# A change to a kernel

A Trainium2 kernel in raw Bass. Each change is traced through the code before it is run; then its result is given, and at the end why.

## The kernel

This version passes the check below. Parts that the changes do not touch are left out, as marked.

~~~python
from contextlib import ExitStack
import concourse.bass as bass
from concourse import mybir
F32 = mybir.dt.float32
F16 = mybir.dt.float16
I32 = mybir.dt.int32
U32 = mybir.dt.uint32
ALU = mybir.AluOpType
ACT = mybir.ActivationFunctionType
AX = mybir.AxisListType
RMAX = bass.bass_isa.ReduceOp.max
P = 128
EPS = 1e-5
EXPONENT_AT = 23
def build(nc, x, src, dst, w1l, w1r, b1, w2l, w2r, b2, router_w, ew1, eb1, ew2, eb2, out):
    N, D = x.shape
    E = src.shape[0]
# ... lines 18 to 36 stand in the diff
    MAX_TILES = (TOPK * N) // P + NE
    MIN_TILES = (TOPK * N) // P
    YS_TILES = MAX_TILES + 1
# ... lines 40 to 46 stand in the diff
        def sem(name):
            return ctx.enter_context(nc.semaphore(name))
        bank = [ctx.enter_context(nc.psum_tensor(f"bank{i}", [P, 512], F32)) for i in range(4, 8)]
        counts_ps = ctx.enter_context(nc.psum_tensor("counts_ps", [P, 4, 512], F32))
# ... lines 51 to 54 left out
        xs_dram = nc.dram_tensor("xs_dram", (NE * REGION, D), F32, kind="Internal").ap()
# ... lines 56 to 94 stand in the diff
            n = 1
            for d in shape:
                n *= d
            a = adj_flat[0:parts, used[0]:used[0] + 2 * n].bitcast(dt)
            used[0] += 2 * n
            assert used[0] <= NT * AC - AC
            return a.rearrange("p (a b) -> p a b", b=shape[1]) if len(shape) == 2 else a
        dchunk = early([CHUNK], I32, NCH)
        dchunk_f = early([CHUNK], F32, NCH)
        dnext = early([2], I32, NCH)
# ... lines 105 to 138 stand in the diff
            a = flat[:, used[0]:used[0] + 2 * n].bitcast(dt)
            used[0] += 2 * n
            if len(shape) == 2:
                a = a.rearrange("p (a b) -> p a b", b=shape[1])
            if len(shape) == 3:
                a = a.rearrange("p (a b c) -> p a b c", b=shape[1], c=shape[2])
            return a
# ... lines 146 to 163 left out
        posm = later([TOPK, NE], F32)
        slot_f = later([TOPK], F32)
# ... lines 166 to 172 stand in the diff
            assert moe_used[0] <= NT * AC
# ... lines 174 to 212 left out
        names = ["edges_in", "x_in", "w_in", "consts", "iota", "first_ge", "firsts", "chunk_ix", "chunk_in", "start_ix",
                 "run_in", "keys", "keys_tr", "keys_in", "onehot", "counted", "adj_in", "wsq", "wnorm", "wsum", "wroot",
                 "scaled", "var_in", "rstd_in", "normed", "nrm_tr", "nrm_t_in", "projected", "hi_in", "yz_in", "z_out",
# ... lines 216 to 222 stand in the diff
        y2_in = [sem(f"y2_in{c}") for c in range(NQ)]
        chain = sem("dve_chain")
        xe_in = [sem(f"xe_in{h}") for h in range(2)]
# ... lines 226 to 229 left out
        block = ctx.enter_context(nc.Block())
# ... lines 231 to 236 stand in the diff
        def _(sp):
            sp.dma_start(dchunk, chunks).then_inc(S["edges_in"], 16)
            sp.dma_start(dnext[0:NCH - 1, 0:1], chunks[1:NCH, 0:1]).then_inc(S["edges_in"], 16)
            sp.dma_start(xt[:, :], x[0:P, :]).then_inc(S["x_in"], 16)
            for to, (l, r) in ((w, (w1l, w1r)), (w2_early, (w2l, w2r))):
                sp.dma_start(to[:, :, 0:D], l.rearrange("(k p) n -> p k n", p=P)).then_inc(S["w_in"], 16)
                sp.dma_start(to[:, :, D:2 * D], r.rearrange("(k p) n -> p k n", p=P)).then_inc(S["w_in"], 16)
            for b, v in ((b1b, b1), (b2b, b2)):
                sp.dma_start(b[:, :], v.rearrange("(a n) -> a n", a=1).to_broadcast((P, D))).then_inc(S["w_in"], 16)
            with sp.Fori(0, NT - 2) as t:
# ... lines 247 to 249 left out
                sp.dma_start(tile_rows(z1_dram, t), zt[:, :]).then_inc(S["z_out"], 16)
            sp.wait_ge(S["pad_ok"], 1)
            sp.dma_start(xt[0:LAST, :], x[(NT - 1) * P:N, :]).then_inc(S["x_in"], 16)
            for t in range(NT - 2, NT):
                sp.wait_ge(S["yz_in"], t + 1)
                sp.dma_start(z1_dram[t * P:(t + 1) * P, :], zt[:, :]).then_inc(S["z_out"], 16)
# ... lines 256 to 265 stand in the diff
            sp.dma_start(w[:, :, D:2 * D], w2r.rearrange("(k p) n -> p k n", p=P)).then_inc(S["w_in"], 16)
            sp.wait_ge(S["z_out"], 16 * NT)
            sp.dma_start(zi[:, :], z1_dram[0:P, :]).then_inc(S["z_in"], 16)
            with sp.Fori(0, NT - 1) as t:
                sp.wait_ge(S["h_in"], t + 1)
                sp.dma_start(zi[:, :], tile_rows(z1_dram, t + 1)).then_inc(S["z_in"], 16)
                sp.wait_ge(S["yz_in"], t + 1 + NT)
                sp.dma_start(tile_rows(z2_dram, t), zt[:, :]).then_inc(S["y2_out"], 16)
# ... lines 274 to 317 left out
            pairs = sp.value_load(npair_i[0:1, 0:1], min_val=MIN_PAIRS, max_val=(MAX_TILES + 1) // 2)
# ... lines 319 to 345 left out
        @block.gpsimd
# ... lines 347 to 361 stand in the diff
            for k in range(NG):
# ... lines 363 to 366 left out
            with pool.Fori(0, NT) as t:
                pool.wait_ge(S["var_in"], t + 1)
                g.tensor_tensor(stat[:, 8:9], stat[:, 9:10], stat[:, 10:11], ALU.pow).then_inc(S["rstd_in"], 1)
# ... lines 370 to 381 left out
                pool.sem_inc(S["pool_held"], 1)
# ... lines 383 to 395 left out
            pairs = pool.value_load(npair_i[0:1, 0:1], min_val=MIN_PAIRS, max_val=(MAX_TILES + 1) // 2)
# ... lines 397 to 402 left out
            def gather(t, s):
                pool.wait_ge(S["gix_in"], t + 1)
                pool.sem_inc(S["pool_held"], 1)
# ... lines 406 to 409 left out
            gather(0, 0)
# ... lines 411 to 445 stand in the diff
            count = [0]
            base = [0]
            def link(ins):
                count[0] += 1
# ... lines 450 to 455 stand in the diff
            dve.wait_ge(S["edges_in"], 32)
# ... lines 457 to 470 stand in the diff
            for q, a in zip(wsq, (w[:, :, :], w2_early)):
                v.tensor_tensor(q, a, a, ALU.mult).then_inc(S["wsq"], 1)
            dve.wait_ge(S["chunk_in"], 16 * NG)
            for k in range(NG):
# ... lines 475 to 481 stand in the diff
            v.tensor_reduce(scl[:, 0:1], bank[3][:, 0:D], AX.X, ALU.max)
            v.tensor_reduce(scl[:, 1:3], bank[3][:, :].rearrange("p (s n) -> p s n", s=2), AX.X, ALU.add)
            v.tensor_reduce(scl[:, 3:4], bank[1][:, 0:D], AX.X, ALU.max)
            v.tensor_reduce(scl[:, 4:5], b1sq, AX.X, ALU.add).then_inc(S["wsum"], 1)
# ... lines 486 to 496 left out
            dve.wait_ge(S["run_in"], 32 * NG)
# ... lines 498 to 503 left out
            link(v.scalar_tensor_tensor(key_f, blk_i, float(WD), rel, ALU.mult, ALU.add))
# ... lines 505 to 517 stand in the diff
                link(v.bn_stats(stat[:, 0:6], xt[:, :]))
                dve.sem_inc(S["held"], 1)
                link(v.bn_aggr(stat[:, 6:8], stat[:, 0:6]))
                v.tensor_scalar(stat[:, 9:10], stat[:, 7:8], EPS, None, ALU.add).then_inc(S["var_in"], 1)
# ... lines 522 to 527 left out
            def split_y(t, out_, bias, scale):
                dve.wait_ge(S["hi_in"], t + 1)
                v.scalar_tensor_tensor(out_[0], bank[1][:, 0:D], scale, out_[1], ALU.mult, ALU.subtract)
                v.tensor_tensor(zt[:, :], bank[1][:, D:2 * D], bias, ALU.add).then_inc(S["yz_in"], 1)
# ... lines 532 to 534 left out
            s1 = scl_i[:, 8:9].bitcast(F32)
# ... lines 536 to 555 stand in the diff
                base[0] = (t - 1) * per
# ... lines 557 to 559 left out
            count[0] += per * (NT - 3)
# ... lines 561 to 573 stand in the diff
                def then(ins, at=0):
                    n[0] += 1
                    ins.then_inc(S["all_keys"], 1)
# ... lines 577 to 583 stand in the diff
                v.tensor_copy(edge_dst, edge_i).then_inc(S["all_free"], 1)
                dve.wait_ge(S["all_in"], 32)
# ... lines 586 to 589 left out
                with dve.Fori(0, NW) as wi:
                    at, before = wi * 5, n[0]
# ... lines 592 to 599 left out
                    dve.sem_inc(S["held"], 1)
                    with dve.Fori(0, STEPS // 2) as i:
                        for q in range(2):
# ... lines 603 to 622 stand in the diff
                    dve.wait_ge(S["z_out"], 16 * NT)
# ... lines 624 to 643 stand in the diff
            link(v.tensor_scalar(base_e, iota_e, float(REGION), None, ALU.mult))
            link(v.tensor_scalar(rdeg[:, :], rdeg[:, :], i2, None, ALU.mult))
            def x2_and_norm(t, s, first=False, alone=False):
# ... lines 647 to 654 stand in the diff
                link(v.bn_stats(stat[:, 0:6], zt[:, :]))
                dve.sem_inc(S["held"], 1)
                link(v.bn_aggr(stat[:, 6:8], stat[:, 0:6]))
                v.tensor_scalar(stat[:, 9:10], stat[:, 7:8], EPS, None, ALU.add).then_inc(S["var_in"], 1)
# ... lines 659 to 670 left out
                dve.sem_inc(S["held"], 1)
# ... lines 672 to 753 left out
            v.tensor_scalar(npair_i[:, 0:1], npair_i[:, 1:2], 1, None, ALU.logical_shift_right).then_inc(S["table"], 1)
# ... lines 755 to 764 left out
            pairs = dve.value_load(npair_i[0:1, 0:1], min_val=MIN_PAIRS, max_val=(MAX_TILES + 1) // 2)
# ... lines 766 to 815 left out
        def _(pe):
            te = nc.tensor
# ... lines 818 to 825 stand in the diff
                for k in range(KD):
                    last = te.matmul(b[:, :], ones[:, :], q[:, k, :], start=(k == 0), stop=(k == KD - 1))
# ... lines 828 to 839 stand in the diff
                last.then_inc(S["nrm_tr"], 1)
            def project(t):
                pe.wait_ge(S["nrm_t_in"], t + 1)
                pe.wait_ge(S["yz_in"], t)
                for k in range(KD):
# ... lines 845 to 865 stand in the diff
                                last = te.matmul(bank[1][:, :], nrm_t[:, k * P:(k + 1) * P], w[:, k, :],
                                                 start=(k == 0), stop=(k == KD - 1))
                            last.then_inc(S["projected"], 1)
# ... lines 869 to 920 stand in the diff
            project(2 * NT - 1)
            def route(t, s, step, rows=P):
                if step == 0:
                    pe.wait_ge(S["normed"], t + 1 + NT)
                    pe.wait_ge(S["nrm_t_in"], t + 2 * NT)
                    for k in range(KD):
                        last = te.transpose(bank[0][:, k * P:(k + 1) * P], tok[s][:, k * P:(k + 1) * P], ident[:, :])
                    last.then_inc(S["nrm_tr"], 1)
                if step == 1:
                    pe.wait_ge(S["nrm_t_in"], t + 1 + 2 * NT)
                    for k in range(KD):
                        last = te.matmul(bank[1][:, 0:NE], nrm_t[:, k * P:(k + 1) * P], rw_t[:, k, :],
                                         start=(k == 0), stop=(k == KD - 1))
                    last.then_inc(S["logits"], 1)
                if step == 2:
                    pe.wait_ge(S["masks"], t + 1)
                    te.matmul(bank[3][:, 0:NE], tri[0:rows, :], both[0:rows, :], start=True, stop=True)
                    te.matmul(bank[3][:, NE:2 * NE], ones[0:rows, :], both[0:rows, :], start=True, stop=True
                              ).then_inc(S["prefix"], 1)
# ... lines 940 to 956 stand in the diff
            pe.wait_ge(S["rw_in"], 16 * KD)
            pe.wait_ge(S["iota"], 6)
# ... lines 959 to 972 left out
            pairs = pe.value_load(npair_i[0:1, 0:1], min_val=MIN_PAIRS, max_val=(MAX_TILES + 1) // 2)
# ... lines 974 to 998 left out
        def _(act):
            a = nc.scalar
# ... lines 1001 to 1006 stand in the diff
                a.activation(nrm_t[:, :], bank[0][:, 0:D], func).then_inc(S["nrm_t_in"], 1)
# ... lines 1008 to 1031 stand in the diff
                with act.Fori(0, NW) as wi:
# ... lines 1033 to 1036 left out
                act.wait_ge(S["all_kept"], NW + 1)
                act.sem_inc(S["all_done"], 1)
            def phase2(t, first=False):
                turn(t + NT, ACT.Relu)
                if not first:
                    act.wait_ge(S["y2_out"], 32 * t)
                high(t + NT, yo[:, D:2 * D], scl_i[:, 9:10].bitcast(F32))
# ... lines 1044 to 1046 left out
            def phase3(t):
                act.wait_ge(S["nrm_tr"], t + 1 + 2 * NT)
# ... lines 1049 to 1055 stand in the diff
            pairs = act.value_load(npair_i[0:1, 0:1], min_val=MIN_PAIRS, max_val=(MAX_TILES + 1) // 2)
            def turn_rows():
                for h in range(2):
                    a.activation(xe_t[h], counts_ps[:, h, 0:D], ACT.Copy).then_inc(S["xe_t_in"], 1)
            act.wait_ge(S["xe_tr"], 1)
# ... lines 1061 to 1088 left out
~~~

## The check

Each version is built for the chip and then run in the instruction-level simulator with its race detector on. The run must end, and the outputs must be finite and agree with the reference within bounds. A version can fail by a data race, a semaphore race, a deadlock, NaN or inf, wrong values, a read of memory that it has not written, or a refusal by the build. The simulator fills memory that was never written with NaN and refuses most reads of bytes that still belong to an earlier tile. The race detector takes semaphore waits and drains, with what follows from them, as order. Queue order serves between TensorE's matmuls and transposes, except in the row-tile case below; on another engine it does not order a compute instruction's write after an earlier compute instruction's read, whatever the distance. It also counts as data races, when nothing orders them, two engines on one PSUM bank and 32-partition quadrant, reads included; two matmuls from different row tiles of one tiling mode into one bank and quadrant; and two Pool instructions in which different Q7 cores both read or both write the same 16 partitions, the cores being counted from each operand's start partition. A wait on an engine's compute instruction covers its earlier compute instructions. Most reads of SBUF or PSUM bytes last written under another tensor's name are refused, padding included.

## Change 1, to the kernel above

~~~diff
--- before.py
+++ after.py
@@ -18,19 +18,22 @@
     KD = D // P
     NT = -(-N // P)
     LAST = N - (NT - 1) * P
-    WD = 12
+    WD = 4
     KEYS = NT * WD
-    WPG = 88
-    NG = 3
-    NW = NG * WPG
-    NPAIR = NW // 2
-    RUN = 250
-    JE = RUN // 2
-    PAIRS_PER_TILE = 4
-    CHUNK = 400
+    GW = 8
+    HALF = 4
+    TILE_GROUPS = P // (GW * WD)
+    NW = -(-N // (GW * WD)) * GW
+    NGROUP = NW // GW
+    WPP = 112
+    NG = NW // WPP
+    RUN = 125
+    FIRSTS = 4
+    CHUNK = FIRSTS * RUN
     NCH = E // CHUNK
+    ALL_COLS = 400
+    ALL_ROWS = E // ALL_COLS
     AC = NT * P
-    YW = 2 * D + 2
     NE = router_w.shape[0]
     TOPK = 2
     REGION = N + P + (-(N + P)) % 16
@@ -40,7 +43,8 @@
     SPARE = YS_TILES - MIN_TILES
     MIN_PAIRS = (TOPK * N) // P // 2
     NTAB = MAX_TILES + 5
-    assert NCH <= P and NCH * CHUNK == E and NW * WD >= N and KEYS <= 512 and NW * WD <= AC
+    assert NCH <= P and NCH * CHUNK == E and ALL_ROWS <= P and ALL_ROWS * ALL_COLS == E
+    assert NW == NG * WPP and N <= NW * WD <= AC and KEYS <= P and GW == 2 * HALF and HALF * P == 512
     with ExitStack() as ctx:
         def sb(name, shape, dt):
             return ctx.enter_context(nc.sbuf_tensor(name, shape, dt))
@@ -56,39 +60,45 @@
         ys_dram = nc.dram_tensor("ys_dram", ((YS_TILES + SPARE) * P, D), F32, kind="Internal").ap()
         ys_rows = ys_dram[0:YS_TILES * P, :]
         adj = sb("adj", [P, NT, AC], F16)
-        y = sb("y", [P, NT, YW], F16)
+        y = sb("y", [P, NT, 2 * D], F16)
         w = sb("w", [P, KD, 2 * D], F32)
         b1b = sb("b1b", [P, D], F32)
         b2b = sb("b2b", [P, D], F32)
         ident = sb("ident", [P, P], F32)
         ones = sb("ones", [P, P], F32)
-        iota_h = sb("iota_h", [P, KEYS], F16)
-        oh_src = sb("oh_src", [P, 2, 4, P], F16)
-        oh_key = sb("oh_key", [P, 2, 4, KEYS], F16)
-        key_t = sb("key_t", [P, 2, NW], F32)
-        lo_t = sb("lo_t", [P, 2, NW], F32)
+        one_h = sb("one_h", [P, 1], F16)
+        iota_4 = sb("iota_4", [P, P, HALF], F16)
+        onehots = sb("onehots", [P, 2 * GW * (P + KEYS)], F16)
+        oh_src = onehots[:, 0:2 * GW * P].rearrange("p (s c) -> p s c", s=2)
+        oh_key = onehots[:, 2 * GW * P:].rearrange("p (s c) -> p s c", s=2)
+        key_t = sb("key_t", [P, 2 * ALL_COLS], F16)
+        lo_t = sb("lo_t", [P, 2 * ALL_COLS], F16)
         rows = sb("rows", [P, 4 * D], F32)
         xt, nrm, nrm_t, zi = (rows[:, k * D:(k + 1) * D] for k in range(4))
         zt = sb("zt", [P, D], F32)
         yo = sb("yo", [P, 2 * D], F16)
         stat = sb("stat", [P, 16], F32)
         rdeg = sb("rdeg", [P, NT], F32)
+        rdeg1 = sb("rdeg1", [P, NT], F32)
         scl = sb("scl", [P, 16], F32)
         scl_i = sb("scl_i", [P, 16], I32)
-        flag = sb("flag", [P, 8], F32)
-        flag_all = sb("flag_all", [P, 8], F32)
+        flag = sb("flag", [P, 16], F32)
+        flag_all = sb("flag_all", [P, 16], F32)
         flag_i = sb("flag_i", [P, 2], I32)
-        edge_i = rows[0:NCH, 0:CHUNK].bitcast(I32)
-        edge_lo = rows[0:NCH, 2 * D:2 * D + CHUNK]
-        edge_dst = key_t[0:NCH, :, :].rearrange("p a b -> p (a b)")[:, 0:CHUNK]
-        edge_blk = lo_t[0:NCH, :, :].rearrange("p a b -> p (a b)")[:, 0:CHUNK]
+        edge_i = rows[0:ALL_ROWS, 0:ALL_COLS].bitcast(I32)
+        edge_lo = rows[0:ALL_ROWS, 2 * D:2 * D + ALL_COLS]
+        edge_dst = key_t[0:ALL_ROWS, :].bitcast(F32)
+        edge_blk = lo_t[0:ALL_ROWS, :].bitcast(F32)
         w_flat = w[:, :, :].rearrange("p k n -> p (k n)")
-        edge_key = w_flat[0:NCH, 0:CHUNK]
-        edge_rel = w_flat[0:NCH, CHUNK:2 * CHUNK]
-        zero_h = yo[0:NCH, 0:P]
-        window_at = stat[0:NCH, 15:16]
+        edge_key = w_flat[0:ALL_ROWS, 0:ALL_COLS]
+        edge_rel = w_flat[0:ALL_ROWS, ALL_COLS:2 * ALL_COLS]
+        zero_h = yo[0:ALL_ROWS, 0:P]
+        window_at = stat[0:ALL_ROWS, 15:16]
         STEP = 4
-        STEPS = CHUNK // STEP
+        STEPS = ALL_COLS // STEP
+        all_src = oh_src[0:ALL_ROWS, :, 0:STEP * P].rearrange("p s (c k) -> p s c k", c=STEP)
+        all_key = oh_key[0:ALL_ROWS, :, 0:STEP * KEYS].rearrange("p s (c k) -> p s c k", c=STEP)
+        all_iota = iota_4[0:ALL_ROWS, :, 0:1].rearrange("p k a -> p (k a)")
         used = [0]
         adj_flat = adj[:, :, :].rearrange("p b c -> p (b c)")
         def early(shape, dt, parts=P):
@@ -105,34 +115,34 @@
         dnext_f = early([2], F32, NCH)
         falls = early([CHUNK], F32, NCH)
         wstart = early([NW], I32, NCH)
-        below = early([NW], F32, NCH)
-        wlo_i = early([4], I32, WPG)
-        wlo = early([4], F32, WPG)
-        row_f = early([NG], F32, WPG)
-        row_u = early([NG], U32, WPG)
-        crow = early([NG, CHUNK], I32, WPG)
-        cless = early([NG, CHUNK], F32, WPG)
-        start_f = early([NG], F32, WPG)
-        start_u = early([NG], U32, WPG)
-        cnt_f = early([NG], F32, WPG)
-        run_d = early([NG, RUN], I32, WPG)
-        run_s = early([NG, RUN], I32, WPG)
-        rel = early([NG, RUN], F32, WPG)
-        valid = early([NG, RUN], F32, WPG)
-        inside = early([NG, RUN], F32, WPG)
-        blk_i = early([NG, RUN], I32, WPG)
-        lo_i = early([NG, RUN], I32, WPG)
-        key_f = early([NG, RUN], F32, WPG)
-        key1 = early([NG, RUN], F32, WPG)
-        lo1 = early([NG, RUN], F32, WPG)
-        last_in = early([NG], F32, WPG)
-        not_end = early([NG], F32, WPG)
+        below = early([FIRSTS, NW], F32, NCH)
+        wlo_i = early([NG], I32, WPP)
+        wlo = early([NG], F32, WPP)
+        row_f = early([NG], F32, WPP)
+        row_u = early([NG], U32, WPP)
+        crow = early([NG, RUN], I32, WPP)
+        cless = early([NG, RUN], F32, WPP)
+        start_f = early([NG], F32, WPP)
+        start_u = early([NG], U32, WPP)
+        cnt_f = early([NG], F32, WPP)
+        run_d = early([NG, RUN], I32, WPP)
+        run_s = early([NG, RUN], I32, WPP)
+        rel = early([NG, RUN], F32, WPP)
+        valid = early([NG, RUN], F32, WPP)
+        inside = early([NG, RUN], F32, WPP)
+        blk_i = early([NG, RUN], I32, WPP)
+        lo_i = early([NG, RUN], I32, WPP)
+        key_f = early([NG, RUN], F32, WPP)
+        key1 = early([NG, RUN], F32, WPP)
+        lo1 = early([NG, RUN], F32, WPP)
+        last_in = early([NG], F32, WPP)
+        not_end = early([NG], F32, WPP)
+        deg_eq = early([NT * P // WD, WD], F16, RUN)
         b1sq = early([D], F32)
         w2_early = early([KD, 2 * D], F32)
         wsq = [early([KD, 2 * D], F32) for _ in range(2)]
-        oh_flat = oh_key[:, :, :, :].rearrange("p a b c -> p (a b c)")
         oh_used = [0]
-        def later(shape, dt, flat=oh_flat, used=oh_used):
+        def later(shape, dt, flat=onehots, used=oh_used):
             n = 1
             for d in shape:
                 n *= d
@@ -166,7 +176,7 @@
         slot_u = [later([TOPK], U32) for _ in range(2)]
         coef = later([NT, TOPK], F32)
         slots = later([NT, TOPK], U32)
-        assert oh_used[0] <= 2 * 4 * KEYS
+        assert oh_used[0] <= 2 * GW * (P + KEYS)
         moe_used = [0]
         def expert(shape, dt):
             a = later(shape, dt, adj_flat, moe_used)
@@ -216,7 +226,7 @@
                  "agg", "z_in", "h_in", "y2_out", "x2_in", "out_sem", "pad_ok", "flag_in", "flag_all",
                  "tri_in", "rw_in", "u_ready", "u_out", "logits", "top", "expd", "masks", "prefix", "slots", "scattered",
                  "flag_out", "all_in", "all_free", "all_keys", "all_onehot", "all_counted", "all_open", "all_window", "all_kept",
-                 "all_done", "held", "pool_held", "table", "padded", "zeros", "ew_in", "xe_in", "xe_tr", "xe_t_in", "hid", "hb_in", "ge_in", "ge_tr",
+                 "all_done", "deg_eq", "deg_counted", "pe_step", "held", "pool_held", "table", "padded", "zeros", "ew_in", "xe_in", "xe_tr", "xe_t_in", "hid", "hb_in", "ge_in", "ge_tr",
                  "ge_t_in", "ye_ps", "ye_in", "ye_out", "gix_in", "yg_in", "ug_in", "og_in", "og_out"]
         S = {n: sem(n) for n in names}
         NQ = 5
@@ -231,6 +241,7 @@
         runs_src = src[0:E].rearrange("(p c) -> p c", c=RUN)
         runs_dst = dst[0:E].rearrange("(p c) -> p c", c=RUN)
         chunks = dst.rearrange("(p c) -> p c", c=CHUNK)
+        runs_of_dst = dst.rearrange("(p c) -> p c", c=RUN)
         def tile_rows(ap, t):
             return ap[bass.ds(t * P, P), :]
         @block.sync
@@ -256,10 +267,10 @@
             sp.wait_ge(S["flag_out"], 1)
             with sp.If(sp.value_load(flag_i[0:1, 0:1], min_val=0, max_val=1) == 1):
                 sp.wait_ge(S["projected"], NT)
-                sp.wait_ge(S["adj_in"], NPAIR)
-                sp.dma_start(edge_i, chunks).then_inc(S["all_in"], 16)
+                sp.wait_ge(S["adj_in"], NGROUP)
+                sp.dma_start(edge_i, dst.rearrange("(p c) -> p c", c=ALL_COLS)).then_inc(S["all_in"], 16)
                 sp.wait_ge(S["all_free"], 1)
-                sp.dma_start(edge_i, src.rearrange("(p c) -> p c", c=CHUNK)).then_inc(S["all_in"], 16)
+                sp.dma_start(edge_i, src.rearrange("(p c) -> p c", c=ALL_COLS)).then_inc(S["all_in"], 16)
                 sp.wait_ge(S["all_done"], 1)
             sp.wait_ge(S["projected"], NT)
             sp.dma_start(w[:, :, 0:D], w2l.rearrange("(k p) n -> p k n", p=P)).then_inc(S["w_in"], 16)
@@ -347,15 +358,15 @@
         def _(pool):
             g = nc.gpsimd
             g.iota(wstart, [[WD, NW]], base=0, channel_multiplier=0).then_inc(S["iota"], 1)
-            g.iota(wlo_i[:, 0:NG], [[WD * WPG, NG]], base=0, channel_multiplier=WD).then_inc(S["iota"], 1)
-            g.iota(iota_h[:, :], [[1, KEYS]], base=1, channel_multiplier=0,
+            g.iota(wlo_i, [[WD * WPP, NG]], base=0, channel_multiplier=WD).then_inc(S["iota"], 1)
+            g.iota(iota_4[:, :, :], [[1, P], [0, HALF]], base=1, channel_multiplier=0,
                    allow_small_or_imprecise_dtypes=True).then_inc(S["iota"], 1)
             pool.wait_ge(S["consts"], 1)
             g.affine_select(out=ident[:, :], in_=ident[:, :], compare_op=ALU.not_equal, fill=1.0, base=0,
                             pattern=[[-1, P]], channel_multiplier=1).then_inc(S["iota"], 1)
             pool.wait_ge(S["chunk_ix"], 1)
             for k in range(NG):
-                g.indirect_dma_start(crow[:, k, :], None, chunks,
+                g.indirect_dma_start(crow[:, k, :], None, runs_of_dst,
                                      bass.IndirectOffsetOnAxis(ap=row_u[:, k:k + 1], axis=0)
                                      ).then_inc(S["chunk_in"], 16)
             pool.wait_ge(S["start_ix"], 1)
@@ -411,35 +422,35 @@
             with pool.Fori(0, NT // RING) as i:
                 for q in range(RING):
                     gather(i * RING + (q + 1), (q + 1) % RING)
-        def pair_onehots(dve, pair, slot):
-            dve.wait_ge(S["counted"], pair * 2 - 2)
-            pair_onehots_now(pair, slot)
-        def pair_onehots_now(pair, slot):
-            for h in range(2):
-                for j in range(2):
-                    w = pair * 2 + h
-                    nc.vector.tensor_scalar(oh_src[0:JE, slot, 2 * h + j, :], iota_h[0:JE, 0:P],
-                                            lo_t[0:JE, j, bass.ds(w, 1)], None, ALU.is_equal)
-                    last = nc.vector.tensor_scalar(oh_key[0:JE, slot, 2 * h + j, :], iota_h[0:JE, :],
-                                                   key_t[0:JE, j, bass.ds(w, 1)], None, ALU.is_equal)
-                last.then_inc(S["onehot"], 1)
-        def pair_counts(pe, pair, slot):
-            for h in range(2):
-                pe.wait_ge(S["onehot"], pair * 2 + h + 1)
-                for j in range(2):
-                    last = nc.tensor.matmul(counts_ps[:, 2 * slot + h, 0:KEYS], oh_src[0:JE, slot, 2 * h + j, :],
-                                            oh_key[0:JE, slot, 2 * h + j, :], start=(j == 0), stop=(j == 1))
-                last.then_inc(S["counted"], 1)
-        def pair_keep(act, pair, slot):
-            act.wait_ge(S["counted"], pair * 2 + 2)
+        def group_onehots(dve, group, slot):
+            dve.wait_ge(S["counted"], group - 1)
+            group_onehots_now(group, slot)
+        def group_onehots_now(group, slot):
+            for oh, n, of in ((oh_src, P, lo_t), (oh_key, KEYS, key_t)):
+                last = nc.vector.tensor_tensor(
+                    oh[0:RUN, slot, :].rearrange("p (g k w) -> p g k w", g=2, w=HALF),
+                    iota_4[0:RUN, 0:n, :].rearrange("p (g k) w -> p g k w", g=1).to_broadcast((RUN, 2, n, HALF)),
+                    of[0:RUN, bass.ds(group * GW, GW)].rearrange("p (g a w) -> p g a w", g=2, a=1
+                                                                 ).to_broadcast((RUN, 2, n, HALF)), ALU.is_equal)
+            last.then_inc(S["onehot"], 1)
+        def group_counts(pe, group, slot):
+            pe.wait_ge(S["onehot"], group + 1)
+            for g in range(2):
+                stat_g = oh_src[0:RUN, slot, g * HALF * P:(g + 1) * HALF * P].rearrange("p (k w) -> p k w", w=HALF)
+                mov_g = oh_key[0:RUN, slot, g * HALF * KEYS:(g + 1) * HALF * KEYS].rearrange("p (k w) -> p k w", w=HALF)
+                for h in range(HALF):
+                    last = nc.tensor.matmul(counts_ps[:, 2 * slot + g, h * P:h * P + KEYS],
+                                            stat_g[:, :, h:h + 1].rearrange("p k a -> p (k a)"),
+                                            mov_g[:, :, h:h + 1].rearrange("p k a -> p (k a)"), start=True, stop=True)
+            last.then_inc(S["counted"], 1)
+        def group_keep(act, group, slot):
+            act.wait_ge(S["counted"], group + 1)
             nc.scalar.activation(
-                adj[:, :, bass.ds(pair * 2 * WD, 2 * WD)].rearrange("p b (h d) -> p b h d", h=2),
-                counts_ps[:, 2 * slot:2 * slot + 2, 0:KEYS].rearrange("p h (b d) -> p b h d", d=WD),
+                adj[:, :, bass.ds(group * GW * WD, GW * WD)].rearrange("p b (h d) -> p b h d", d=WD),
+                counts_ps[:, 2 * slot:2 * slot + 2, :].rearrange("p g (w c) -> p (g w) c", w=HALF)[:, :, 0:KEYS]
+                .rearrange("p h (b d) -> p b h d", d=WD),
                 ACT.Copy).then_inc(S["adj_in"], 1)
-        PER3 = 32
-        FIRST_TAIL = NT * PAIRS_PER_TILE
-        TAIL = (NPAIR - FIRST_TAIL) // 2
-        assert NPAIR == FIRST_TAIL + 2 * TAIL
+        PER3 = 34
         @block.vector
         def _(dve):
             v = nc.vector
@@ -450,6 +461,7 @@
                 ins.then_inc(chain, 1)
                 dve.wait_ge(chain, base[0] + count[0])
             v.memset(ident[:, :], 0.0).then_inc(S["consts"], 1)
+            v.memset(one_h[:, :], 1.0)
             v.memset(ones[:, :], 1.0).then_inc(S["consts"], 1)
             v.memset(stat[:, 10:11], -0.5)
             v.memset(flag[:, :], 0.0)
@@ -457,14 +469,16 @@
             v.tensor_copy(dchunk_f, dchunk)
             link(v.tensor_copy(dnext_f[0:NCH - 1, 0:1], dnext[0:NCH - 1, 0:1]))
             dve.wait_ge(S["iota"], 3)
-            v.tensor_scalar(below, wstart, dchunk_f[:, 0:1], None, ALU.is_gt).then_inc(S["first_ge"], 1)
-            v.tensor_copy(wlo[:, 0:NG], wlo_i[:, 0:NG])
+            for j in range(FIRSTS):
+                last = v.tensor_scalar(below[:, j, :], wstart, dchunk_f[:, j * RUN:j * RUN + 1], None, ALU.is_gt)
+            last.then_inc(S["first_ge"], 1)
+            v.tensor_copy(wlo, wlo_i)
             v.tensor_tensor(flag[0:NCH - 1, 1:2], dchunk_f[0:NCH - 1, CHUNK - 1:CHUNK], dnext_f[0:NCH - 1, 0:1],
                             ALU.is_gt)
             link(v.tensor_tensor(falls[:, 0:CHUNK - 1], dchunk_f[:, 0:CHUNK - 1], dchunk_f[:, 1:CHUNK], ALU.is_gt))
             v.tensor_reduce(flag[0:NCH, 0:1], falls[:, 0:CHUNK - 1], AX.X, ALU.max)
             dve.wait_ge(S["firsts"], 1)
-            link(v.tensor_scalar(row_f, bank[2][0:WPG, 0:NG], -1.0, 0.0, ALU.add, ALU.max))
+            link(v.tensor_scalar(row_f, bank[2][0:WPP, 0:NG], -1.0, 0.0, ALU.add, ALU.max))
             v.tensor_copy(row_u, row_f).then_inc(S["chunk_ix"], 1)
             dve.wait_ge(S["w_in"], 96)
             v.tensor_tensor(b1sq, b1b[:, :], b1b[:, :], ALU.mult)
@@ -475,7 +489,7 @@
                 ins = v.tensor_scalar(cless[:, k, :], crow[:, k, :], wlo[:, k:k + 1], None, ALU.is_lt)
             link(ins)
             link(v.tensor_reduce(cnt_f, cless, AX.X, ALU.add))
-            link(v.scalar_tensor_tensor(start_f, row_f, float(CHUNK), cnt_f, ALU.mult, ALU.add))
+            link(v.scalar_tensor_tensor(start_f, row_f, float(RUN), cnt_f, ALU.mult, ALU.add))
             link(v.tensor_scalar(start_f, start_f, float(E - RUN), None, ALU.min))
             v.tensor_copy(start_u, start_f).then_inc(S["start_ix"], 1)
             dve.wait_ge(S["wnorm"], 2)
@@ -505,13 +519,22 @@
             link(v.scalar_tensor_tensor(valid, rel, float(WD), inside, ALU.is_lt, ALU.mult))
             v.scalar_tensor_tensor(key1, key_f, 1.0, valid, ALU.add, ALU.mult).then_inc(S["keys"], 1)
             link(v.tensor_scalar(not_end, start_f, float(E - RUN), None, ALU.is_lt))
-            v.scalar_tensor_tensor(flag[0:WPG, 2:2 + NG], rel[:, :, RUN - 1:RUN].rearrange("p g a -> p (g a)"), float(WD),
+            v.scalar_tensor_tensor(flag[0:WPP, 2:2 + NG], rel[:, :, RUN - 1:RUN].rearrange("p g a -> p (g a)"), float(WD),
                                    not_end, ALU.is_lt, ALU.mult).then_inc(S["flag_in"], 1)
-            v.memset(y[:, :, 2 * D:2 * D + 1], 1.0)
+            dve.wait_ge(S["flag_in"], 1)
             dve.wait_ge(S["keys_tr"], 1)
-            v.memset(adj[:, :, NW * WD:AC], 0.0)
-            v.tensor_copy(key_t[0:JE, :, :], counts_ps[0:JE, 0:2, 0:NW])
-            link(v.tensor_copy(lo_t[0:JE, :, :], counts_ps[0:JE, 2:4, 0:NW]))
+            v.memset(deg_eq[:, NW:, :], 0.0)
+            for b in range(2):
+                for d in range(WD):
+                    last = v.tensor_scalar(deg_eq[:, HALF * WPP * b:min(HALF * WPP * (b + 1), NW), d:d + 1]
+                                           .rearrange("p w a -> p (w a)"),
+                                           bank[b][0:RUN, 0:min(HALF, NG - HALF * b) * WPP], float(d), None, ALU.is_equal)
+            last.then_inc(S["deg_eq"], 1)
+            for b in range(2):
+                m = min(HALF, NG - HALF * b) * WPP
+                v.tensor_copy(key_t[0:RUN, HALF * WPP * b:HALF * WPP * b + m], counts_ps[0:RUN, b, 0:m])
+                last = v.tensor_copy(lo_t[0:RUN, HALF * WPP * b:HALF * WPP * b + m], counts_ps[0:RUN, 2 + b, 0:m])
+            link(last)
             v.memset(stat[:, 11:12], 0.0).then_inc(S["scaled"], 1)
             def stats(t):
                 dve.wait_ge(S["x_in"], 16 * (t + 1))
@@ -536,20 +559,22 @@
             s2 = scl_i[:, 9:10].bitcast(F32)
             i1 = scl_i[:, 10:11].bitcast(F32)
             i2 = scl_i[:, 11:12].bitcast(F32)
-            def phase1(t, first=False, pairs=PAIRS_PER_TILE):
+            def phase1(t, first=False, groups=TILE_GROUPS):
                 stats(t)
-                for q in range(pairs):
-                    pair = t * PAIRS_PER_TILE + q
+                for q in range(groups):
+                    group = t * TILE_GROUPS + q
                     if first and q < 2:
-                        pair_onehots_now(pair, q % 2)
+                        group_onehots_now(group, q % 2)
                     else:
-                        pair_onehots(dve, pair, q % 2)
+                        group_onehots(dve, group, q % 2)
                     if q == 0:
                         normalise(t, not first)
                 if not first:
                     dve.wait_ge(S["z_out"], 16 * t)
                 split_y(t, yrow(t), b1b[:, :], s1)
             phase1(0, True)
+            dve.wait_ge(S["deg_counted"], 1)
+            v.memset(adj[:, :, NW * WD:AC], 0.0)
             per = 2
             with dve.Fori(1, NT - 1) as t:
                 start = count[0]
@@ -561,13 +586,10 @@
             dve.wait_ge(S["nrm_tr"], NT - 1)
             link(v.memset(xt[:, :], 0.0))
             v.memset(stat[:, 11:12], 0.0).then_inc(S["pad_ok"], 1)
-            phase1(NT - 1)
-            with dve.Fori(0, TAIL) as i:
-                for q in range(2):
-                    pair_onehots(dve, i * 2 + (FIRST_TAIL + q), q)
+            phase1(NT - 1, groups=NGROUP - (NT - 1) * TILE_GROUPS)
             dve.wait_ge(S["flag_all"], 1)
-            link(v.tensor_reduce(flag_all[:, 5:6], flag_all[:, 0:5], AX.X, ALU.max))
-            v.tensor_copy(flag_i[:, 0:1], flag_all[:, 5:6]).then_inc(S["flag_out"], 1)
+            link(v.tensor_reduce(flag_all[:, 15:16], flag_all[:, 0:2 + NG], AX.X, ALU.max))
+            v.tensor_copy(flag_i[:, 0:1], flag_all[:, 15:16]).then_inc(S["flag_out"], 1)
             dve.wait_ge(S["flag_out"], 1)
             with dve.If(dve.value_load(flag_i[0:1, 0:1], min_val=0, max_val=1) == 1):
                 n = [0]
@@ -577,7 +599,7 @@
                     dve.wait_ge(S["all_keys"], at + n[0])
                 dve.wait_ge(S["projected"], NT)
                 dve.wait_ge(S["z_out"], 16 * NT)
-                dve.wait_ge(S["counted"], NW)
+                dve.wait_ge(S["counted"], NGROUP)
                 dve.wait_ge(S["all_in"], 16)
                 then(v.memset(zero_h, 0.0))
                 then(v.memset(window_at, 0.0))
@@ -603,20 +625,23 @@
                             dve.wait_ge(S["all_counted"], wi * STEPS + i * 2 + (q + 1))
                             for c in range(STEP):
                                 col = (i * 2 + q) * STEP + c
-                                v.tensor_scalar(oh_src[0:NCH, q, c, :], iota_h[0:NCH, 0:P],
+                                v.tensor_scalar(all_src[:, q, c, :], all_iota,
                                                 edge_lo[:, bass.ds(col, 1)], None, ALU.is_equal)
-                                last = v.tensor_scalar(oh_key[0:NCH, q, c, :], iota_h[0:NCH, :],
+                                last = v.tensor_scalar(all_key[:, q, c, :], all_iota[:, 0:KEYS],
                                                        edge_key[:, bass.ds(col, 1)], None, ALU.is_equal)
                             last.then_inc(S["all_onehot"], 1)
-            def phase2(t, first=False):
+                dve.wait_ge(S["deg_counted"], 2)
+            dve.wait_ge(S["deg_counted"], 1)
+            link(v.tensor_scalar(rdeg1[:, :], bank[2][:, 0:NT], 1.0, None, ALU.max))
+            link(v.reciprocal(rdeg[:, :], rdeg1[:, :]))
+            link(v.tensor_scalar(rdeg1[:, :], rdeg[:, :], i1, None, ALU.mult))
+            def phase2(t, s):
                 dve.wait_ge(S["agg"], t + 1)
-                link(v.tensor_scalar(stat[:, 9:10], counts_ps[:, 0, D:D + 1], 1.0, None, ALU.max))
-                link(v.reciprocal(stat[:, 8:9], stat[:, 9:10]))
-                v.tensor_copy(rdeg[:, bass.ds(t, 1)], stat[:, 8:9])
-                link(v.tensor_tensor(stat[:, 11:12], stat[:, 8:9], i1, ALU.mult))
                 dve.wait_ge(S["z_in"], 16 * (t + 1))
+                d = rdeg1[:, bass.ds(t, 1)]
+                link(v.scalar_tensor_tensor(zi[:, :], counts_ps[:, s, 0:D], d, zi[:, :], ALU.mult, ALU.add))
                 dve.wait_ge(S["nrm_tr"], t + NT)
-                v.scalar_tensor_tensor(nrm[:, :], counts_ps[:, 0, 0:D], stat[:, 11:12], zi[:, :], ALU.mult, ALU.add
+                v.scalar_tensor_tensor(nrm[:, :], counts_ps[:, s, D:2 * D], d, zi[:, :], ALU.mult, ALU.add
                                        ).then_inc(S["h_in"], 1)
             def phase2_split(t, first=False):
                 if first:
@@ -624,20 +649,23 @@
                 else:
                     dve.wait_ge(S["y2_out"], 32 * t)
                 split_y(t + NT, (yo[:, 0:D], yo[:, D:2 * D]), b2b[:, :], s2)
-            phase2(0)
-            phase2(1)
+            phase2(0, 0)
+            phase2(1, 1)
             phase2_split(0, True)
-            per = 3
-            with dve.Fori(2, NT) as t:
+            phase2(2, 0)
+            phase2_split(1)
+            per = 2
+            with dve.Fori(1, NT // 2) as i:
                 start = count[0]
-                base[0] = (t - 2) * per
-                phase2(t)
-                phase2_split(t - 1)
+                base[0] = (i - 1) * per
+                for q in range(2):
+                    phase2(i * 2 + (q + 1), (q + 1) % 2)
+                    phase2_split(i * 2 + q)
                 assert count[0] - start == per
             base[0] = 0
-            count[0] += per * (NT - 3)
+            count[0] += per * (NT // 2 - 2)
             phase2_split(NT - 1)
-            dve.wait_ge(S["counted"], NW)
+            dve.wait_ge(S["counted"], NGROUP)
             v.memset(tri, 1.0).then_inc(S["tri_in"], 1)
             dve.wait_ge(S["iota"], 5)
             link(v.tensor_copy(iota_e, iota_ei))
@@ -647,8 +675,10 @@
                 dve.wait_ge(S["agg"], t + 1 + NT)
                 dve.wait_ge(S["z_in"], 16 * (t + 1 + NT))
                 dve.wait_ge(S["x_in"], 16 * (t + 1 + NT))
-                link(v.scalar_tensor_tensor(zt[:, :], counts_ps[:, s, 0:D], rdeg[:, bass.ds(t, 1)], zi[:, :],
-                                            ALU.mult, ALU.add))
+                for half in range(2):
+                    link(v.scalar_tensor_tensor(zt[:, :], counts_ps[:, s, half * D:(half + 1) * D],
+                                                rdeg[:, bass.ds(t, 1)], zt[:, :] if half else zi[:, :],
+                                                ALU.mult, ALU.add))
                 last = v.tensor_tensor(zt[:, :], zt[:, :], xt[:, :], ALU.add)
                 last.then_inc(S["x2_in"], 1)
                 dve.wait_ge(S["x2_in"], t + 1)
@@ -818,8 +848,9 @@
             pe.wait_ge(S["consts"], 2)
             pe.wait_ge(S["first_ge"], 1)
             for k in range(NG):
-                last = te.matmul(bank[2][0:WPG, k:k + 1], below[:, k * WPG:(k + 1) * WPG], ones[0:NCH, 0:1],
-                                 start=True, stop=True)
+                for j in range(FIRSTS):
+                    last = te.matmul(bank[2][0:WPP, k:k + 1], below[:, j, k * WPP:(k + 1) * WPP], ones[0:NCH, 0:1],
+                                     start=(j == 0), stop=(j == FIRSTS - 1))
             last.then_inc(S["firsts"], 1)
             pe.wait_ge(S["wsq"], 2)
             for q, b in zip(wsq, (bank[3], bank[1])):
@@ -828,12 +859,19 @@
                 last.then_inc(S["wnorm"], 1)
             pe.wait_ge(S["keys"], 1)
             pe.wait_ge(S["iota"], 4)
-            for k in range(NG):
-                for j in range(2):
-                    for n, a in ((j, key1), (2 + j, lo1)):
-                        last = te.transpose(counts_ps[0:JE, n, k * WPG:(k + 1) * WPG], a[:, k, j * JE:(j + 1) * JE],
-                                            ident[0:WPG, 0:WPG])
+            pe.wait_ge(S["wsum"], 1)
+            for to, a in ((bank, rel), ((counts_ps[:, 0], counts_ps[:, 1]), key1),
+                          ((counts_ps[:, 2], counts_ps[:, 3]), lo1)):
+                for k in range(NG):
+                    last = te.transpose(to[k // HALF][0:RUN, k % HALF * WPP:(k % HALF + 1) * WPP], a[:, k, :],
+                                        ident[0:WPP, 0:WPP])
             last.then_inc(S["keys_tr"], 1)
+            pe.wait_ge(S["deg_eq"], 1)
+            for t in range(NT):
+                last = te.matmul(bank[2][:, t:t + 1],
+                                 deg_eq[:, t * P // WD:(t + 1) * P // WD, :].rearrange("p w d -> p (w d)"),
+                                 one_h[0:RUN, :], start=True, stop=True)
+            last.then_inc(S["deg_counted"], 1)
             def transposes(t):
                 for k in range(KD):
                     last = te.transpose(bank[0][:, k * P:(k + 1) * P], nrm[:, k * P:(k + 1) * P], ident[:, :])
@@ -845,21 +883,21 @@
                     last = te.matmul(bank[1][:, :], nrm_t[:, k * P:(k + 1) * P], w[:, k, :],
                                      start=(k == 0), stop=(k == KD - 1))
                 last.then_inc(S["projected"], 1)
-            def counts(pair, slot, fresh):
+            def counts(group, slot, fresh):
                 if fresh:
                     pe.wait_ge(S["scaled"], 1)
                 else:
-                    pe.wait_ge(S["adj_in"], pair - 1)
-                pair_counts(pe, pair, slot)
-            def phase1(t, first=False):
-                for q in range(PAIRS_PER_TILE):
-                    counts(t * PAIRS_PER_TILE + q, q % 2, first and q < 2)
+                    pe.wait_ge(S["adj_in"], group - 1)
+                group_counts(pe, group, slot)
+            def phase1(t, first=False, groups=TILE_GROUPS):
+                for q in range(groups):
+                    counts(t * TILE_GROUPS + q, q % 2, first and q < 2)
                     if q == 1:
                         pe.wait_ge(S["normed"], t + 1)
                         if not first:
                             pe.wait_ge(S["nrm_t_in"], t)
                         transposes(t)
-                    if q == 2:
+                    if q == min(2, groups - 1):
                         if first:
                             pe.wait_ge(S["nrm_t_in"], 1)
                             for k in range(KD):
@@ -869,52 +907,64 @@
                         else:
                             project(t)
             phase1(0, True)
-            with pe.Fori(1, NT) as t:
+            with pe.Fori(1, NT - 1) as t:
                 phase1(t)
-            with pe.Fori(0, TAIL) as i:
-                for q in range(2):
-                    counts(i * 2 + (FIRST_TAIL + q), q, False)
-            def aggregate(t, mid, cols):
+            phase1(NT - 1, groups=NGROUP - (NT - 1) * TILE_GROUPS)
+            def aggregate(t, s, mid=None, at=NT // 3, mid2=None, ready=None):
                 for b in range(NT):
-                    if mid is not None and b == NT // 3:
+                    if ready is not None:
+                        ready(b)
+                    if mid is not None and b == at:
                         mid()
-                    a = adj[:, b, bass.ds(t * P, P)]
-                    te.matmul(counts_ps[:, 0, 0:cols], a, y[:, b, D:D + cols], start=(b == 0), stop=False)
-                    last = te.matmul(counts_ps[:, 0, 0:D], a, y[:, b, 0:D], start=False, stop=(b == NT - 1))
+                    if mid2 is not None and b == NT // 4 * 3:
+                        mid2()
+                    last = te.matmul(counts_ps[:, s, :], adj[:, b, bass.ds(t * P, P)], y[:, b, :],
+                                     start=(b == 0), stop=(b == NT - 1))
                 last.then_inc(S["agg"], 1)
-            def phase2(t, first=False):
-                if not first:
+            def phase2(t, s, fresh=False, first=False):
+                if not fresh:
+                    pe.wait_ge(S["h_in"], t - 1)
+                def mid():
                     pe.wait_ge(S["h_in"], t)
-                def mid():
                     pe.wait_ge(S["nrm_t_in"], t + NT - 1)
                     transposes(t + NT - 1)
-                aggregate(t, None if first else mid, D + 1)
+                aggregate(t, s, None if first else mid)
                 if not first:
                     project(t + NT - 1)
             pe.wait_ge(S["flag_out"], 1)
             with pe.If(pe.value_load(flag_i[0:1, 0:1], min_val=0, max_val=1) == 1):
-                pe.wait_ge(S["adj_in"], NPAIR)
+                pe.wait_ge(S["adj_in"], NGROUP)
                 pe.sem_inc(S["all_counted"], 2)
                 with pe.Fori(0, NW) as wi:
                     pe.wait_ge(S["all_kept"], wi + 1)
                     pe.wait_ge(S["all_onehot"], wi * STEPS + 1)
-                    te.matmul(counts_ps[:, 0, 0:KEYS], zero_h, iota_h[0:NCH, :], start=True, stop=False)
+                    te.matmul(counts_ps[:, 0, 0:KEYS], zero_h, all_iota[:, 0:KEYS], start=True, stop=False)
                     with pe.Fori(0, STEPS // 2) as i:
                         for q in range(2):
                             pe.wait_ge(S["all_onehot"], wi * STEPS + i * 2 + (q + 1))
                             for c in range(STEP):
-                                last = te.matmul(counts_ps[:, 0, 0:KEYS], oh_src[0:NCH, q, c, :],
-                                                 oh_key[0:NCH, q, c, :], start=False, stop=False)
+                                last = te.matmul(counts_ps[:, 0, 0:KEYS], all_src[:, q, c, :],
+                                                 all_key[:, q, c, :], start=False, stop=False)
                             last.then_inc(S["all_counted"], 1)
-                    te.matmul(counts_ps[:, 0, 0:KEYS], zero_h, iota_h[0:NCH, :], start=False, stop=True
+                    te.matmul(counts_ps[:, 0, 0:KEYS], zero_h, all_iota[:, 0:KEYS], start=False, stop=True
                               ).then_inc(S["all_window"], 1)
                 pe.wait_ge(S["all_kept"], NW + 1)
+                with pe.Fori(0, NT) as t:
+                    for b in range(NT):
+                        last = te.matmul(bank[2][:, bass.ds(t, 1)], adj[:, b, bass.ds(t * P, P)], one_h[:, :],
+                                         start=(b == 0), stop=(b == NT - 1))
+                    pe.sem_inc(S["pe_step"], 1)
+                pe.wait_ge(S["pe_step"], NT)
+                pe.sem_inc(S["deg_counted"], 1)
             pe.wait_ge(S["w_in"], 128)
-            pe.wait_ge(S["adj_in"], NPAIR)
+            pe.wait_ge(S["adj_in"], NGROUP)
             pe.wait_ge(S["yz_in"], NT)
-            phase2(0, True)
-            with pe.Fori(1, NT) as t:
-                phase2(t)
+            phase2(0, 0, True, True)
+            phase2(1, 1, True)
+            phase2(2, 0)
+            with pe.Fori(1, NT // 2) as i:
+                for q in range(2):
+                    phase2(i * 2 + (q + 1), (q + 1) % 2)
             pe.wait_ge(S["h_in"], NT)
             pe.wait_ge(S["nrm_t_in"], 2 * NT - 1)
             transposes(2 * NT - 1)
@@ -940,17 +990,11 @@
             def phase3(t, s, first=False, route_last=True):
                 if not first:
                     pe.wait_ge(S["x2_in"], t - 1)
-                for b in range(NT):
-                    if first and b % (NT // NQ) == 0:
-                        pe.wait_ge(y2_in[b // (NT // NQ)], 16)
-                    if route_last and b == NT // 2:
-                        route(t - 1, 1 - s, 0)
-                    if route_last and b == NT // 4 * 3:
-                        route(t - 1, 1 - s, 1)
-                    a = adj[:, b, bass.ds(t * P, P)]
-                    te.matmul(counts_ps[:, s, 0:D], a, y[:, b, D:2 * D], start=(b == 0), stop=False)
-                    last = te.matmul(counts_ps[:, s, 0:D], a, y[:, b, 0:D], start=False, stop=(b == NT - 1))
-                last.then_inc(S["agg"], 1)
+                aggregate(t, s,
+                          (lambda: route(t - 1, 1 - s, 0)) if route_last else None, NT // 2,
+                          (lambda: route(t - 1, 1 - s, 1)) if route_last else None,
+                          (lambda b: pe.wait_ge(y2_in[b // (NT // NQ)], 16) if b % (NT // NQ) == 0 else None
+                           ) if first else None)
                 if route_last:
                     route(t - 1, 1 - s, 2)
             phase3(0, 0, True, False)
@@ -1001,6 +1045,7 @@
             act.wait_ge(S["wsum"], 1)
             a.activation(scl[:, 8:13], scl[:, 0:5], ACT.Sqrt).then_inc(S["wroot"], 1)
             act.wait_ge(S["scaled"], 1)
+            act.wait_ge(S["deg_counted"], 1)
             def turn(t, func):
                 act.wait_ge(S["nrm_tr"], t + 1)
                 act.wait_ge(S["projected"], t)
@@ -1008,24 +1053,22 @@
             def high(t, to, scale):
                 act.wait_ge(S["projected"], t + 1)
                 a.activation(to, bank[1][:, 0:D], ACT.Copy, scale=scale).then_inc(S["hi_in"], 1)
-            def phase1(t, first=False):
-                for q in range(PAIRS_PER_TILE):
-                    pair_keep(act, t * PAIRS_PER_TILE + q, q % 2)
+            def phase1(t, first=False, groups=TILE_GROUPS):
+                for q in range(groups):
+                    group_keep(act, t * TILE_GROUPS + q, q % 2)
                     if q == 1:
                         if first:
                             act.wait_ge(S["nrm_tr"], 1)
                             a.activation(nrm_t[:, :], bank[0][:, 0:D], ACT.Copy).then_inc(S["nrm_t_in"], 1)
                         else:
                             turn(t, ACT.Copy)
-                    if q == 2:
+                    if q == min(2, groups - 1):
                         high(t, y[:, bass.ds(t, 1), D:2 * D].rearrange("p a n -> p (a n)"),
                              scl_i[:, 8:9].bitcast(F32))
             phase1(0, True)
-            with act.Fori(1, NT) as t:
+            with act.Fori(1, NT - 1) as t:
                 phase1(t)
-            with act.Fori(0, TAIL) as i:
-                for q in range(2):
-                    pair_keep(act, i * 2 + (FIRST_TAIL + q), q)
+            phase1(NT - 1, groups=NGROUP - (NT - 1) * TILE_GROUPS)
             act.wait_ge(S["flag_out"], 1)
             with act.If(act.value_load(flag_i[0:1, 0:1], min_val=0, max_val=1) == 1):
                 act.sem_inc(S["all_kept"], 1)
@@ -1049,7 +1092,7 @@
                 a.activation(nrm_t[:, :], bank[0][:, 0:D], ACT.Copy).then_inc(S["nrm_t_in"], 1)
                 act.wait_ge(S["top"], t + 1)
                 a.activation(ex, mx, ACT.Exp, bias=neg, accum_out=esum[:, 0:1]).then_inc(S["expd"], 1)
-            act.wait_ge(S["counted"], NW)
+            act.wait_ge(S["counted"], NGROUP)
             with act.Fori(0, NT) as t:
                 phase3(t)
             act.wait_ge(S["table"], 1)
~~~

### Trace

**Step 1. The hunks, in order.**
- Constants: WD 12→4, windows in groups of 8, WPP 112, RUN 125, CHUNK 500, ALL_COLS 400, `YW` removed.
- Asserts: `NW == NG * WPP`, `KEYS <= P`.
- SBUF: `y` loses two columns; new `one_h`, `iota_4`, `onehots`, `rdeg1`; `key_t` and `lo_t` become F16; `flag` is wider; the `edge_*` and `all_*` views change.
- Early buffers: `below` gains an axis, most are resized, `deg_eq` is new. `later` defaults to `onehots`.
- Semaphores `deg_eq`, `deg_counted`, `pe_step` are new.
- SP: wait on `adj_in`, fallback loads. Pool: iota shapes, `runs_of_dst`.
- Helpers `group_onehots/counts/keep`; PER3 32→34.
- DVE: four firsts, degree one-hots from bank[0]/bank[1], key copies, late adj memset, `rdeg1`, two-slot phase 2, two-half phase 3.
- PE: accumulated firsts, `rel` transposes, degree matmuls into bank[2], 512-column aggregation, fallback degrees.
- ACT: wait on `deg_counted`, group keeps.

**Step 2. Sizes.** `w[:, k, :]` fills a 512-column bank, so D=256 and KD=2. The old `NW * WD = 3168 >= N` and `3168 <= AC` give NT=25, AC=3200. The new assert needs NW to be a multiple of 112. N in 3073..3168 gives NW 776, 784 or 792, so it holds for 784 (N from 3105 to 3136): NG=7, NGROUP=98, KEYS=100. E must divide by 400 and 500. E is not printed; 50000 would fit, giving NCH=100, ALL_ROWS=125.

**Step 3. SBUF space, bytes per partition.** adj 160000, y 25600, w 4096, biases 2048, ident and ones 1024, iota_4 1024, onehots 7296, key_t and lo_t 3200, rows 4096, zt 1024, yo 1024, small ones about 530: 210962. The old set is 160000+25700+4096+2048+1024+600+2048+4800+4224+4096+2048+364 = 211048. The total shrinks, below about 208 KiB.

**Step 4. Early pool.** `early` takes `2 * n` fp16, then bitcasts. For F16 `deg_eq` that leaves 6400 elements, so the view is [125, 1600, 4] instead of 800. Does an index go wrong? Windows 0..783 are written, `deg_eq[:, NW:, :]` zeroes up to 1600, and reads stop at 800. All lie in its own range. Total in n units: 1504+784+3136+28+1750+21+8750+14+3200+256+1024+2048 = 22515, limit 38400.

**Step 5. Window starts.** `below[:, j, :]` compares wstart with every 125th dst. PE sums j=0..3 with start at j=0 in each column k, one group open at a time, so clearing bank[2]'s bits harms no open sum. `row_f` indexes 400 rows, and `row*125 + cnt` gives the start.

**Step 6. Transposes.** `rel` goes to bank[0] columns 0:448 and bank[1] 0:336, key1 to counts_ps 0/1, lo1 to 2/3. Bank[1] and bank[3] were read by the norm reductions; `pe.wait_ge(S["wsum"], 1)` follows the last one. DVE reads 448 then min(4,3)*112=336 columns, exactly what was written. `rel` equals 0..3 only for edges in the window. Unprinted lines compute it, but the key formula uses it as dst offset.

**Step 7. Degrees.** Column t uses windows 32t..32t+31, four offsets each: 128 nodes. K is 125 for both `deg_eq` and `one_h[0:RUN]`. `one_h` is set before the second `consts` increment, and PE waits for 2. The old read of bank[2] by `row_f` precedes `keys`. No printed phase-1 or phase-2 code writes bank[2] again before DVE reads it.

**Step 8. Do keeps overwrite live early data?** ACT's first keep waits `scaled` (after key copies) and `deg_counted` (after PE's deg_eq reads). DVE's `memset(adj[:, :, NW * WD:AC])` also follows `deg_counted`, and `keys_tr` covers the transposes. Keeps write columns 0:3136, the memset 3136:3200: disjoint.

**Step 9. One-hot operands.** Output is [125][2][n][4]. The iota steps are 0,4,1; `of` steps are 4,0,1. These are three free dimensions, within the three 3-D patterns the Trainium skill gives for this two-input form. Both SBUF inputs start in quadrant 0. Values to 128 are exact in fp16. `link(last)` orders `lo_t` and `key_t` before use.

**Step 10. Group pipeline.** Group 2 rewrites slot 0 after counted>=1; PE overwrites banks 0,1 after adj_in>=1. Group 50: counted>=49, adj_in>=49. Group 97: 96 and 96. Each semaphore rises once per group, reaching 98. Each matmul writes h*128..h*128+99 with start and stop, so cleared bits leave neighbours' data intact. Keep reads [25][8][4] with steps 4,128,1 and never the 28 gap columns; window order g*4+h matches.

**Step 11. Last tile, groups=2.** `min(2, groups - 1)` is 1. PE counts 96, 97, transposes, projects; ACT keeps both, turns, then high; DVE splits after hi_in. PE's `nrm_t_in` wait is met by ACT's turn, which needs only nrm_tr. No cycle.

**Step 12. Phase 2.** DVE order: tiles 0,1, split 0, tile 2, split 1, then i=1..11 does 3..24 with splits 2..23, then split 24. PE tile 1: mid waits h_in>=1 and transposes NT; DVE tile 1 then writes nrm after nrm_tr>=26. PE tile 2 waits h_in>=1 for bank 0; its project needs yz_in>=26 from split 0, which precedes DVE tile 2. Tile 3 waits h_in>=2, tile 24 waits 23. No deadlock and no bank shared. Chain: per=2, one traced body plus 2*(12-2), 11 trips. `zi` is reloaded only after h_in.

**Step 13. Phase 3.** One more link per tile; PER3 rises by 2, which agrees with two tiles per trip, though that loop is left out. Both halves are linked; `x2_in` follows both reads before slot reuse. y2_in waits fall at b=0,5,..,20.

**Step 14. Reuse and flags.** `later` now covers oh_src too; DVE waits counted>=98 before `tri`. Loaders into that region are not printed. The flag reduction over partitions is left out too; its width must cover 0:9.

**Step 15. Fallback.** `pe.sem_inc(S["pe_step"], 1)` follows matmuls; is it completion? The Trainium skill says a sequencer increment after a matmul is not a completion signal. The branch runs only if a flag is 1, meaning unsorted dst or a window of four nodes beyond 125 edges. At about 64 edges on average for E=50000, an ordinary sorted input does not enter it.

**Step 16. Weighing.** No printed line on the main path fails. The riskiest access is the first keep over `deg_eq`'s bytes, closed by ACT's `wait_ge(S["deg_counted"], 1)`. What remains is the fallback increment and the unseen flag reduction. The forecast is a pass.

Verdict before the run: it passes the check (chance of passing: 80 in 100).

### Result

The version passed the check.

## Why change 1 passed

A near version failed with a data race:

~~~text
RaceCondition: Single-core race (core 0)
WRITE(adj) without proper synchronization with prior op WRITE(adj) which is DVE instruction #61, but this WRITE is only synchronized with DVE instructions through #60.
Prior Instruction I-837 : DVE Memset wait:S[keys_tr]>=1 out=[dt.uint32@adj_set+1568:[[40000, 128], [1600, 25], [1, 32]]] mode=Const constant=0 
Current Instruction I-838 : DVE Memset out=[dt.uint32@adj_set+17555:[[40000, 125], [1, 1632]]] mode=Const constant=0 
~~~

From that version to this one:

~~~diff
--- before.py
+++ after.py
@@ -524,5 +524,4 @@
             dve.wait_ge(S["flag_in"], 1)
             dve.wait_ge(S["keys_tr"], 1)
-            v.memset(adj[:, :, NW * WD:AC], 0.0)
             v.memset(deg_eq[:, NW:, :], 0.0)
             for b in range(2):
@@ -575,4 +574,6 @@
                 split_y(t, yrow(t), b1b[:, :], s1)
             phase1(0, True)
+            dve.wait_ge(S["deg_counted"], 1)
+            v.memset(adj[:, :, NW * WD:AC], 0.0)
             per = 2
             with dve.Fori(1, NT - 1) as t:
~~~

`deg_eq` lives inside `adj`. `early` reserves `2 * n` fp16 and bitcasts to F16, so the 125-partition view holds 1600 windows of four. The buffers before it take 15987 units, so it spans fp16 31974 to 38374 of `adj`'s row. The columns zeroed by `adj[:, :, NW * WD:AC]` (3136 to 3200 of each 3200-wide block) cross it in blocks 9, 10 and 11.

In the near version that memset stood directly before `v.memset(deg_eq[:, NW:, :], 0.0)`. The message's second write starts at word 17555, fp16 35110, and is 1632 words long. It meets block 10 (35136 to 35200) and block 11 (38336 to 38374). Both instructions are on the Vector engine with no wait between them. The message supplies the deciding rule: the second write was synchronised only through #60, the first being #61. The later one-hots would also have overwritten zeroed padding in block 9 (31974 to 32000).

Now the padding memset follows `dve.wait_ge(S["deg_counted"], 1)`. PE raises that after its `deg_eq` matmuls, and those wait for `S["deg_eq"]`, raised after the memset and all one-hots. ACT's own `act.wait_ge(S["deg_counted"], 1)` holds back the keeps. PE's later `pe.wait_ge(S["yz_in"], NT)` orders its phase 2 reads after the padding memset.

The trace in hindsight. The forecast was right. Step 8 decided it: it tied both the keeps and the padding memset to `deg_counted`, though it did not mention the overlap with the `deg_eq` memset. Step 4's count is confirmed by the message: 1600 - 784 = 816 windows, 3264 fp16, 1632 words. Step 2's 784 windows match the 32-word padding.

Step 11 is false: ACT's turn "needs only nrm_tr". `turn` also waits `S["projected"], t`, here 24, which earlier projections meet. Step 15's "beyond 125 edges" is slightly off: the flag tests whether the run's last edge, `rel[:, :, RUN - 1:RUN]`, is still below `WD`, so a window of exactly 125 edges that does not start at `E - RUN` sets it too.

Steps 2, 5 and 15 guessed E=50000; steps 13 and 14 leaned on left-out lines, and the pass removes those doubts only for the simulated input. Step 15's `pe_step` increment still stands in the passing version. Whether the fallback branch ran is not shown, so its safety on a chip is not settled.

To carry over. When scratch views are carved from a buffer that also receives padding writes, compute both byte ranges, including the scratch's over-allocated tail. Place the padding write behind a wait that covers the scratch's last write and last read, even when the writes share the Vector engine.
